# A change to a kernel

A Trainium2 kernel in raw Bass. Each change is traced through the code before it is run; then its result is given, and at the end why.

## The inputs

From the reference program:

~~~python
kernel_name = 'mk_adj_resnorm_d2_adj_128_e488b9'
_drawn_inputs = setup_inputs
def setup_inputs(seed: int = 0):
    np.random.seed(seed)
    _w = jnp.asarray
    def _rec_inputs():
        import jax
        import jax.numpy as jnp
        _gk = jax.random.key(seed)
        x = -0.000929 + 1 * jax.random.normal(jax.random.fold_in(_gk, 1), (8192, 128), jnp.float32)
        _a = jax.random.bernoulli(jax.random.fold_in(_gk, 2), 0.00390625, (8192, 8192))
        _a = jnp.logical_or(_a, jnp.swapaxes(_a, -1, -2))
        _a = jnp.logical_or(_a, jnp.eye(8192, dtype=bool))
        adj = _a.astype(jnp.int32)
        return x, adj
    x, adj = _rec_inputs()
    def _L0_gnn_setup():
        import jax
        import jax.numpy as jnp
        import numpy as np
        from jax import lax
        N = 8192
        F = 128
        CHUNK = 64
        key = jax.random.key(seed)
        kx, ka = jax.random.split(key)
        X = jax.random.normal(kx, (N, F), dtype=jnp.float32)
        adj = jax.random.randint(ka, (N, N), 0, 2, dtype=jnp.int32)
        return {'X': X, 'adj': adj}
    _L0_gnn_all = _L0_gnn_setup()
    _L0_gnn_in = {k: v for k, v in _L0_gnn_all.items() if k in ()}
    del _L0_gnn_all
    def _L1_gnn_setup():
        import jax, jax.numpy as jnp
        import numpy as np
        N = 8192
        IN = 128
        OUT = 128
        THR = 0.0001
        ALPHA = 0.2
        NEG = -1000000000.0
        key = jax.random.key(seed)
        k1, k2, k3, k4 = jax.random.split(key, 4)
        inp = jax.random.normal(k1, (N, IN), jnp.float32)
        W = jax.random.normal(k2, (IN, OUT), jnp.float32) * (1.414 * np.sqrt(2.0 / (IN + OUT)))
        a = jax.random.normal(k3, (2 * OUT, 1), jnp.float32) * (1.414 * np.sqrt(2.0 / (2 * OUT + 1)))
        adj = jax.random.randint(k4, (N, N), 0, 2, jnp.int32)
        return {'input': inp, 'W': W, 'a': a, 'adj': adj, 'M': N}
    _L1_gnn_all = _L1_gnn_setup()
    _L1_gnn_in = {k: v for k, v in _L1_gnn_all.items() if k in ('W', 'a', )}
    del _L1_gnn_all
    return {
        "x": x,
        "adj": adj,
        "L1_gnn_W": _L1_gnn_in["W"],
        "L1_gnn_a": _L1_gnn_in["a"],
    }
def setup_inputs(seed=0):
    import zlib
    import numpy as np
    out = dict(_drawn_inputs(seed))
    spreads = {}
    factors = {}
    for name, (base, spread) in spreads.items():
        noise = np.random.default_rng([zlib.crc32(name.encode()), seed]).standard_normal(out[name].shape)
        drawn = base * np.exp(spread * noise) if base else spread * noise
        out[name] = jnp.asarray(drawn.astype(out[name].dtype))
    for name, factor in factors.items():
        out[name] = (out[name] * factor).astype(out[name].dtype)
    return out
~~~

## The kernel

This version passes the check below. Parts that the changes do not touch are left out, as marked.

~~~python
from contextlib import ExitStack
import concourse.bass as bass
from concourse import mybir
P = 128
ALU = mybir.AluOpType
ACT = mybir.ActivationFunctionType
AX_X = mybir.AxisListType.X
BF16 = mybir.dt.bfloat16
F32 = mybir.dt.float32
I32 = mybir.dt.int32
BJ = P - 1
BLOCKS = 5
GROUPS = 13
NBLK = GROUPS * BLOCKS
GCOLS = BLOCKS * BJ
CHUNK = 512
TILES = CHUNK // P
PICKS = 5
PACK = 3
WORDS = 2
FAR = 3.0e38
BIG = 2.0 ** 96
BAD = -1.0e31
THR = 0.0001
ALPHA = 0.2
EPS = 1e-5
FLOOR = -1.0e38
NO_LOGIT = -1.0e20
TINY = 1.0e-30
FAINT = 2.0 ** -60
def resnorm_graph_kernel(nc, x, adj, W, a, out):
    N, F = x.shape
    OUT = W.shape[1]
    assert F == P and OUT == P
    CHUNKS = N // CHUNK
    START = [min(g * GCOLS, N - GCOLS) for g in range(GROUPS)]
    assert (GROUPS - 1) * GCOLS < N <= GROUPS * GCOLS
    NT = N // P
    TOTAL = CHUNKS * GROUPS
    CU = NBLK
    PIECES = 4
    PW = N // PIECES
    WIDE = 1024
    MAX_SLOTS = TOTAL * BLOCKS * BJ
    two_apart = [g % 3 for g in range(GROUPS - 1)] + [1]
    three_apart = [g % 3 for g in range(GROUPS - 1)] + [3]
    sel_slot = [j % 2 for j in range(CU - 1)] + [2]
    d_dram = nc.dram_tensor("d_scratch", (1, N), F32, kind="Internal").ap()
    pen_dram = nc.dram_tensor("pen_scratch", (N, N), BF16, kind="Internal").ap()
    ctx = ExitStack()
    with ctx:
        def sb(name, shape, dt):
            return ctx.enter_context(nc.sbuf_tensor(name, shape, dt))
        def sem(name):
            return ctx.enter_context(nc.semaphore(name))
# ... lines 56 to 64 left out
        ones_f = sb("ones_f", [P, 1], F32)
        low = sb("low", [P, 1], F32)
        l0 = ExitStack()
        def sb0(name, shape, dt):
            return l0.enter_context(nc.sbuf_tensor(name, shape, dt))
# ... lines 70 to 73 left out
        code = sb0("code", [P, 4, BLOCKS, CHUNK], BF16)
        sel_x = sb0("sel_x", [P, CHUNK], BF16)
        best = sb0("best", [P, BLOCKS, CHUNK], F32)
        pen_o = sb0("pen_o", [P, TILES, GCOLS], BF16)
        rank_w = sb0("rank_w", [P, P], BF16)
        floor_k = sb0("floor_k", [P, P + PICKS], F32)
        code_k = sb0("code_k", [P, P + PICKS], F32)
        counts = sb0("counts", [BLOCKS, CHUNK], BF16)
        picks_f = sb0("picks_f", [BLOCKS, 1], F32)
        packed_f = sb0("packed_f", [BLOCKS, 1], F32)
        words_f = sb0("words_f", [1, WORDS], F32)
        pack_w = sb0("pack_w", [BLOCKS, 1], F32)
        packed_row = sb0("packed_row", [1, WORDS * PACK], F32)
        picks = sb0("picks", [1, 4, WORDS], I32)
        low_g = sb0("low_g", [P, GROUPS, F], F32)
        low_p = sb0("low_p", [P, F], F32)
        low_c = sb0("low_c", [P, 4], F32)
        gone = sb0("gone", [1, 4, F], F32)
        gone_b = sb0("gone_b", [1, 3, F], BF16)
        with nc.sbuf_tensor("sel", [P, 3, BLOCKS, CHUNK], BF16) as sel:
            pass
        m_acc = sb0("m_acc", [P, CHUNK], F32)
        m_max = sb0("m_max", [P, CHUNK], F32)
        m_x = sb0("m_x", [P, TILES, F], F32)
# ... lines 98 to 106 left out
        def sb1(name, shape, dt):
            return l1.enter_context(nc.sbuf_tensor(name, shape, dt))
# ... lines 109 to 127 left out
        ps = ctx.enter_context(nc.psum_tensor("ps", [P, 8, 512], F32))
        ps_g, ps_x, ps_c = ps[:, 0:BLOCKS, :], ps[:, 5, :], ps[:, 6, :]
# ... lines 130 to 151 left out
        code_ready = sem("code_ready")
        groups_done = sem("groups_done")
        counts_moved = sem("counts_moved")
        picks_ready = sem("picks_ready")
        pick_step = sem("pick_step")
        pack_summed = sem("pack_summed")
        packs_moved = sem("packs_moved")
        sel_ready = sem("sel_ready")
        pair_done = [sem("pair_done0"), sem("pair_done1")]
        pair_kept = [sem("pair_kept0"), sem("pair_kept1")]
        solo_done = sem("solo_done")
# ... lines 163 to 165 left out
        x_sel = sem("x_sel")
# ... lines 167 to 203 left out
        MID = 13
        THR_STEPS = 8
        FIN_A, FIN_B = 2, 5
        QT = NT // 4
        RUNS = N // WIDE
        HALF = RUNS // PIECES
        ring = [j % 3 for j in range(RUNS)]
        back = [2, 2] + [3] * (RUNS - 2)
        block = ctx.enter_context(nc.Block())
        def carry(eng):
            eng.sem_inc(waits_carried, 1)
        def read_picks(eng, m, slot):
            carry(eng)
            words = [eng.value_load(picks[:, slot:slot + 1, n], min_val=0, max_val=128 ** PACK - 1)
                     for n in range(WORDS)]
            return [eng.snap((words[q // PACK] >> (7 * (q % PACK))) & 127, min_val=0, max_val=BJ - PICKS)
                    for q in range(BLOCKS)]
        @block.sync
        def _(sp):
            for s, credit in ((groups_done, 1), (picks_ready, 1), (pair_kept[0], 1), (pair_kept[1], 1),
# ... lines 224 to 227 left out
            def load_adj(c, g, t):
                sp.dma_start(adj_i[:, t, :],
                             adj[bass.ds(c * CHUNK + t * P, P), START[g]:START[g] + GCOLS]
                             ).then_inc(adj_loaded[t], 16)
# ... lines 232 to 240 left out
            def move_counts(m, slot):
                sp.wait_ge(code_ready, (m + 1) * BLOCKS)
                sp.wait_ge(picks_ready, m + 1)
                carry(sp)
                sp.dma_start(counts[:, :], code[0:1, slot, :, :]).then_inc(counts_moved, 16)
            def move_packs(m):
                sp.wait_ge(pick_step, 3 * (m + 1))
                carry(sp)
                sp.dma_start(packed_row[:, 0:BLOCKS], packed_f[:, :]).then_inc(packs_moved, 16)
            def keep_pen(c, g, t):
                sp.dma_start(pen_dram[bass.ds(c * CHUNK + t * P, P), START[g]:START[g] + GCOLS], pen_o[:, t, :]
                             ).then_inc(pen_kept[t], 16)
# ... lines 253 to 255 left out
                    load_adj(0, g, t)
                    keep_pen(0, g - 1, t)
            move_counts(0, three_apart[0])
            move_packs(0)
            with sp.Fori(0, CHUNKS) as c:
                nxt = sp.snap((c + 1) & (CHUNKS - 1), min_val=0, max_val=CHUNKS - 1)
                for g in range(GROUPS):
                    m = c * GROUPS + g
                    move_counts(m + 1, three_apart[(g + 1) % GROUPS])
                    for t in range(TILES):
                        sp.wait_ge(pen_made, TILES * (m + 3) + t + 1)
                        carry(sp)
                        load_adj(c if g + 4 < GROUPS else nxt, (g + 4) % GROUPS, t)
                        keep_pen(c if g + 3 < GROUPS else nxt, (g + 3) % GROUPS, t)
                        if t == 1:
                            move_packs(m + 1)
            sp.wait_ge(layer0_done, 1)
            for t in range(TILES):
                sp.wait_ge(adj_loaded[t], 16 * (TOTAL + 4))
            with sp.Fori(0, CHUNKS) as c:
                sp.wait_ge(m_dve, c * MID)
# ... lines 277 to 288 left out
            def load_pen(t, k):
                n = PIECES * t + k
                sp.wait_ge(counted, n + 1)
                carry(sp)
                sp.dma_start(pen[:, k % 2, :], pen_dram[bass.ds(t * P, P), k * PW:(k + 1) * PW]
                             ).then_inc(pen_in[k % 2], 16)
# ... lines 295 to 304 left out
        def _(pool):
            steps = [0]
            def step(ins):
                steps[0] += 1
                ins.then_inc(const_step, 1)
                pool.wait_ge(const_step, steps[0])
            step(pool.memset(adj_b[:, :, :, :, :], 1.0))
            step(pool.memset(ones_f[:, :], 1.0))
            for tile in (ident, identf):
                step(pool.memset(tile[:, :], 0.0))
                step(pool.affine_select(out=tile[:, :], in_=tile[:, :], compare_op=ALU.not_equal,
                                        fill=1.0, base=0, pattern=[[-1, P]], channel_multiplier=1))
            step(pool.memset(rank_w[:, :], 1.0))
            step(pool.affine_select(out=rank_w[:, :], in_=rank_w[:, :], compare_op=ALU.is_gt,
                                    fill=0.0, base=0, pattern=[[1, P]], channel_multiplier=-1))
            step(pool.affine_select(out=rank_w[:, :], in_=rank_w[:, :], compare_op=ALU.not_equal,
                                    fill=128.0, base=0, pattern=[[-1, P]], channel_multiplier=1))
            step(pool.memset(rank_w[:, 0:1], 1.0))
            step(pool.memset(rank_w[0:1, :], 0.0))
            step(pool.memset(rank_w[0:1, 0:1], 128.0))
            step(pool.iota(code_k[:, :], pattern=[[1, P + PICKS]], base=128, channel_multiplier=0,
                           allow_small_or_imprecise_dtypes=True))
            step(pool.memset(floor_k[:, :], 0.0))
            step(pool.tensor_copy(floor_k[0:1, :], code_k[0:1, :]))
            for q in range(BLOCKS):
                step(pool.affine_select(out=pack_w[:, :], in_=ones_f[0:BLOCKS, :] if q == 0 else pack_w[:, :],
                                        compare_op=ALU.not_equal, fill=128.0 ** (q % PACK), base=-q,
                                        pattern=[[-1, 1]], channel_multiplier=1))
            step(pool.memset(packed_row[:, :], 0.0))
            step(pool.memset(big[:, :], BIG))
            pool.memset(half[:, :], BIG / 2).then_inc(const_ready, 1)
            pool.memset(x_all[0:1, :, :], FAR).then_inc(row_clear, 1)
        @block.scalar
        def _(act):
            act.wait_ge(const_ready, 1)
            def convert(m, g, t):
                act.wait_ge(adj_loaded[t], 16 * (m + 1))
                act.activation(adj_b[:, two_apart[g], t, :, 1:P],
                               adj_i[:, t, :].rearrange("p (b j) -> p b j", j=BJ),
                               ACT.Sign).then_inc(converted, 1)
                if not isinstance(m, int) or m > 0:
                    act.wait_ge(pen_kept[t], 16 * m)
                act.activation(pen_o[:, t, :], adj_i[:, t, :], ACT.Relu, bias=big[:, 0:1], scale=-BIG
                               ).then_inc(pen_made, 1)
            def take_transposed(u, j):
                act.wait_ge(t_done, u + 1)
                if not isinstance(u, int) or u > 1:
                    act.wait_ge(rank_done, u if j == 0 else u - 1)
                act.activation(adj_t[:, j % 2, :], ps_t[:, (j % 2) * CHUNK:(j % 2 + 1) * CHUNK], ACT.Square
                               ).then_inc(t_out, 1)
            def take_code(u, g, q):
                act.wait_ge(rank_done, u + 1)
                act.activation(code[:, three_apart[g], q, :], ps_c[:, :], ACT.Copy).then_inc(code_ready, 1)
            for g in range(2):
                for t in range(TILES):
                    convert(g, g, t)
                for q in range(BLOCKS):
                    take_transposed(g * BLOCKS + q, g * BLOCKS + q)
                    take_code(g * BLOCKS + q, g, q)
            for t in range(TILES):
                convert(2, 2, t)
            for g in range(GROUPS):
                blocks = slice(g * BLOCKS, (g + 1) * BLOCKS)
                act.wait_ge(x_loaded[g], 16)
                act.wait_ge(row_clear, 1)
                act.activation(parts[:, 0, blocks, :], x_all[:, blocks, :], ACT.Copy).then_inc(hi_ready, 1)
                act.wait_ge(rest_ready, g + 1)
                act.activation(parts[:, 1, blocks, :], x_all[:, blocks, :], ACT.Copy).then_inc(mid_ready, 1)
# ... lines 373 to 387 left out
                        if k == 0:
                            act.wait_ge(groups_done, m + 1)
                        take_code(b + 2 * BLOCKS, ga, k)
            act.wait_ge(layer0_done, 1)
            with act.Fori(0, CHUNKS) as c:
                act.wait_ge(m_turned, c + 1)
                act.activation(m_max[:, :], ps_a[:, :], ACT.Copy).then_inc(m_maxout, 1)
                act.wait_ge(m_dve, MID * c + 7)
                act.activation(m_st[:, 4, :], m_st[:, 3, :], ACT.Sqrt).then_inc(m_std, 1)
# ... lines 397 to 404 left out
            def bend(t, par):
                act.wait_ge(turned, RUNS * t + RUNS)
                act.activation(wts[:, par, N - PW:N], dcol[:, N - PW:N], ACT.Relu,
                               bias=s_all[:, bass.ds(t, 1)], scale=1.0 - ALPHA).then_inc(bent_ready, 1)
            def count(t, par, k):
                act.wait_ge(logit_ready, PIECES * t + k + 1)
                act.activation(pen[:, k % 2, :], wts[:, par, k * PW:(k + 1) * PW], ACT.Sign, bias=half[:, 0:1],
                               accum_out=cnt4[:, par, k:k + 1]).then_inc(counted, 1)
            def exps(t, par, k):
                w = wts[:, par, k * PW:(k + 1) * PW]
                act.wait_ge(shift_ready, t + 1)
                act.wait_ge(counted, PIECES * t + k + 3)
                act.activation(w, w, ACT.Exp, bias=col[:, par, 2:3],
                               accum_out=sum4[:, par, k:k + 1]).then_inc(exp_done, 1)
            def take_turned(t, j):
                J = RUNS * t + j
                act.wait_ge(turned, J + 1 + 2 * RUNS)
                act.wait_ge(mixed, J + 1)
                act.activation(wT[:, j % 2, :], ps[:, 2 * ring[j]:2 * ring[j] + 2, :].rearrange("p a b -> p (a b)"),
                               ACT.Copy).then_inc(turned_out, 1)
            def elu(t):
                act.wait_ge(fin_step, (FIN_A + FIN_B) * t + FIN_A)
                act.activation(t_p[:, :], t_e[:, :], ACT.Exp).then_inc(elu_exp, 1)
# ... lines 428 to 477 left out
        def _(pe):
            pe.wait_ge(const_ready, 1)
            def transposes(u, m, g, q):
                j = g * BLOCKS + q
                if q == 0:
                    pe.wait_ge(converted, TILES * (m + 1))
                if not isinstance(u, int) or u > 1:
                    pe.wait_ge(t_out, u if j == 0 else u - 1)
                h = (j % 2) * CHUNK
                for t in range(TILES):
                    last = pe.transpose(ps_t[:, h + t * P:h + (t + 1) * P], adj_b[:, two_apart[g], t, q, :], ident[:, :])
                last.then_inc(t_done, 1)
            def ranks(u, g, q):
                j = g * BLOCKS + q
                pe.wait_ge(t_out, u + 1)
                if not isinstance(u, int) or u > 0:
                    pe.wait_ge(code_ready, u)
                pe.matmul(ps_c[:, :], rank_w[:, :], adj_t[:, j % 2, :], start=True, stop=True
                          ).then_inc(rank_done, 1)
            slots = pe.alloc_register("pe_slots")
            pe.reg_mov(slots, 0)
            def gather(dst, blk, picked):
                for part in range(3):
                    last = pe.matmul(dst, parts[:, part, blk, :], picked, start=(part == 0), stop=(part == 2))
                return last
            def gather_extra(slot, blk):
                pe.wait_ge(x_sel, slot + 1)
                gather(ps_x[:, :], blk, sel_x[:, :]).then_inc(x_gathered, 1)
# ... lines 506 to 514 left out
            with pe.Fori(0, CHUNKS) as c:
                for g in range(GROUPS):
                    m = c * GROUPS + g
                    ga = (g + 2) % GROUPS
                    pe.wait_ge(picks_ready, m + 2)
                    extras = read_picks(pe, m, three_apart[g])
                    for k in range(PICKS):
                        j = g * BLOCKS + k
                        b = c * CU + j
                        transposes(b + 2 * BLOCKS, m + 2, ga, k)
                        pe.wait_ge(sel_ready, b + 1)
                        for p in range(2):
                            pe.wait_ge(pair_kept[p], b + 1)
                            for q in (2 * p, 2 * p + 1):
                                last = gather(ps_g[:, q, :], g * BLOCKS + q, sel[:, sel_slot[j], q, :])
                            last.then_inc(pair_done[p], 1)
                        ranks(b + 2 * BLOCKS, ga, k)
                        pe.wait_ge(solo_kept, b + 1)
                        gather(ps_g[:, 4, :], g * BLOCKS + 4, sel[:, sel_slot[j], 4, :]).then_inc(solo_done, 1)
                        with pe.If(extras[k] > 0):
                            base = pe.snap(slots, min_val=0, max_val=MAX_SLOTS)
                            with pe.Fori(0, extras[k]) as e:
                                gather_extra(base + e, g * BLOCKS + k)
                            pe.reg_add(slots, slots, extras[k])
            with pe.Fori(0, CHUNKS) as c:
                pe.wait_ge(w_loaded, 32)
                pe.wait_ge(m_taken, c + 1)
# ... lines 542 to 562 left out
            def turn(t, par, j):
                pe.wait_ge(thr_done, PIECES * t + j // HALF + 1)
                pe.wait_ge(turned_out, RUNS * t + j - back[j] + 3)
                for i in range(WIDE // P):
                    b = WIDE // P * j + i
                    last = pe.transpose(ps[:, 2 * ring[j] + i // 4, (i % 4) * P:(i % 4 + 1) * P],
                                        wts[:, par, b * P:(b + 1) * P], identf[:, :])
                last.then_inc(turned, 1)
            def mix(t, par, j):
                pe.wait_ge(turned_out, RUNS * t + j + 3)
                for i in range(WIDE // P):
                    b = WIDE // P * j + i
                    last = pe.matmul(po[par], wT[:, j % 2, i * P:(i + 1) * P], hid[:, b, :],
                                     start=(b == 0), stop=(b == NT - 1))
                last.then_inc(mixed, 1)
# ... lines 578 to 586 left out
        def _(dve):
# ... lines 588 to 629 left out
            for part in (0, 2):
                dve.tensor_copy(parts[0:1, part, :, :], gone_b[:, part, :].unsqueeze(1).broadcast_to([1, NBLK, F])
                                ).then_inc(gone_ready, 1)
            def pick_counts(m):
                dve.wait_ge(counts_moved, 16 * (m + 1))
                dve.tensor_reduce(picks_f[:, :], counts[:, :], AX_X, ALU.max).then_inc(pick_step, 1)
                dve.wait_ge(pick_step, 3 * m + 1)
                dve.tensor_scalar(packed_f[:, :], picks_f[:, :], -128.0 - PICKS, 0.0,
                                  ALU.add, ALU.max).then_inc(pick_step, 1)
                dve.wait_ge(pick_step, 3 * m + 2)
                dve.tensor_tensor(packed_f[:, :], packed_f[:, :], pack_w[:, :], ALU.mult
                                  ).then_inc(pick_step, 1)
            def pack_counts(m, slot):
                dve.wait_ge(packs_moved, 16 * (m + 1))
                dve.tensor_reduce(words_f[:, :], packed_row[:, :].rearrange("p (l k) -> p l k", k=PACK),
                                  AX_X, ALU.add).then_inc(pack_summed, 1)
                dve.wait_ge(pack_summed, m + 1)
                dve.tensor_scalar(picks[:, slot, :], words_f[:, :], 0.0, None, ALU.add
                                  ).then_inc(picks_ready, 1)
            slots = dve.alloc_register("dve_slots")
            dve.reg_mov(slots, 0)
            def select(b, j):
                g, k = divmod(j, PICKS)
                if k == 0:
                    dve.wait_ge(code_ready, b + BLOCKS)
                if not isinstance(b, int):
                    dve.wait_ge(solo_done, b - 1)
                dve.tensor_scalar(sel[:, sel_slot[j], :, :], code[:, three_apart[g], :, :], floor_k[:, k:k + 1],
                                  128.0 + k, ALU.max, ALU.is_equal).then_inc(sel_ready, 1)
            def keep_pair(b, j, c, p):
                dve.wait_ge(pair_done[p], b + 1)
                acc, got = best[:, 2 * p:2 * p + 2, :], ps_g[:, 2 * p:2 * p + 2, :]
                if j == 0:
                    dve.wait_ge(maxima_kept, c + 1)
                    dve.tensor_copy(acc, got).then_inc(pair_kept[p], 1)
                else:
                    dve.wait_ge(pair_kept[p], b + 1)
                    dve.tensor_tensor(acc, acc, got, ALU.max).then_inc(pair_kept[p], 1)
            def keep_solo(b, j, c):
                dve.wait_ge(solo_done, b + 1)
                if j == 0:
                    dve.tensor_copy(best[:, 4, :], ps_g[:, 4, :]).then_inc(solo_kept, 1)
                else:
                    dve.wait_ge(solo_kept, b + 1)
                    dve.tensor_tensor(best[:, 4, :], best[:, 4, :], ps_g[:, 4, :], ALU.max).then_inc(solo_kept, 1)
            def select_extra(slot, q, k):
                dve.tensor_scalar(sel_x[:, :], code[:, slot, q, :],
                                  floor_k[:, bass.ds(k + PICKS, 1)], code_k[:, bass.ds(k + PICKS, 1)],
                                  ALU.max, ALU.is_equal).then_inc(x_sel, 1)
            def keep_extra(slot, b):
                dve.wait_ge(x_gathered, slot + 1)
                dve.wait_ge(pair_kept[0], b + 2)
                dve.tensor_tensor(best[:, 0, :], best[:, 0, :], ps_x[:, :], ALU.max).then_inc(x_maxed, 1)
                dve.wait_ge(x_maxed, slot + 1)
                carry(dve)
            pick_counts(0)
            pack_counts(0, three_apart[0])
            select(0, 0)
            with dve.Fori(0, CHUNKS) as c:
                for g in range(GROUPS):
                    m = c * GROUPS + g
                    dve.wait_ge(picks_ready, m + 2)
                    extras = read_picks(dve, m, three_apart[g])
                    for k in range(PICKS):
                        j = g * BLOCKS + k
                        b = c * CU + j
                        with dve.If(extras[k] > 0):
                            select_extra(three_apart[g], k, 0)
                        keep_pair(b, j, c, 0)
                        select(b + 1, (j + 1) % CU)
                        keep_pair(b, j, c, 1)
                        keep_solo(b, j, c)
                        with dve.If(extras[k] > 0):
                            base = dve.snap(slots, min_val=0, max_val=MAX_SLOTS)
                            keep_extra(base, b)
                            with dve.If(extras[k] > 1):
                                with dve.Fori(1, extras[k]) as e:
                                    select_extra(three_apart[g], k, e)
                                    keep_extra(base + e, b)
                            dve.reg_add(slots, slots, extras[k])
                        if k == 1:
                            pick_counts(m + 1)
                        if k == 3:
                            pack_counts(m + 1, three_apart[(g + 1) % GROUPS])
                    dve.sem_inc(groups_done, 1)
                for p in range(2):
                    dve.wait_ge(pair_kept[p], (c + 1) * CU + 1)
                dve.tensor_tensor(best[:, 0:2, :], best[:, 0:2, :], best[:, 2:4, :], ALU.max).then_inc(maxima_step, 1)
                dve.wait_ge(maxima_step, 2 * c + 1)
# ... lines 719 to 721 left out
                dve.tensor_tensor(nodes[:, bass.ds(c * CHUNK, CHUNK)], best[:, 0, :], best[:, 4, :], ALU.max
                                  ).then_inc(maxima_kept, 1)
            dve.wait_ge(maxima_kept, CHUNKS + 1)
            dve.wait_ge(sel_ready, TOTAL * BLOCKS + 1)
            dve.sem_inc(layer0_done, 1)
            with dve.Fori(0, CHUNKS) as c:
                done = [0]
                def step(ins):
                    done[0] += 1
                    ins.then_inc(m_dve, 1)
                    dve.wait_ge(m_dve, MID * c + done[0])
                def per_row(stat):
                    return m_st[:, stat, :].unsqueeze(2).broadcast_to([P, TILES, F])
# ... lines 735 to 781 left out
            def shift(t, par):
                dve.wait_ge(logit_ready, PIECES * (t + 1))
                dve.tensor_reduce(col[:, par, 0:1], dmax4[:, par, :], AX_X, ALU.max).then_inc(dmax_ready, 1)
                dve.wait_ge(dmax_ready, t + 1)
                dve.tensor_scalar(col[:, par, 2:3], col[:, par, 0:1], NO_LOGIT, -1.0, ALU.max, ALU.mult
                                  ).then_inc(shift_ready, 1)
            def row_step(t, n, ins):
                ins.then_inc(thr_step, 1)
                dve.wait_ge(thr_step, THR_STEPS * t + n)
            def totals(t, par):
                dve.wait_ge(exp_done, PIECES * (t + 1))
                row_step(t, 1, dve.tensor_reduce(col[:, par, 3:4], sum4[:, par, :], AX_X, ALU.add))
                row_step(t, 2, dve.tensor_scalar(col[:, par, 4:5], col[:, par, 3:4], TINY, THR, ALU.max, ALU.mult))
            def threshold(par, k):
                w = wts[:, par, k * PW:(k + 1) * PW]
                dve.scalar_tensor_tensor(w, w, col[:, par, 4:5], w, ALU.is_ge, ALU.mult).then_inc(thr_done, 1)
            def factor(t, par):
                def cl(n):
                    return col[:, par, n:n + 1]
                row_step(t, 3, dve.tensor_scalar(cl(3), cl(3), TINY, None, ALU.max))
                row_step(t, 4, dve.reciprocal(cl(5), cl(3)))
                row_step(t, 5, dve.scalar_tensor_tensor(cl(6), cl(5), THR, cl(5), ALU.is_gt, ALU.mult))
                dve.wait_ge(counted, PIECES * (t + 1) + 2)
                row_step(t, 6, dve.tensor_reduce(cl(7), cnt4[:, par, :], AX_X, ALU.add))
                row_step(t, 7, dve.tensor_scalar(cl(9), cl(7), 0.5, 0.5 * N, ALU.mult, ALU.add))
                row_step(t, 8, dve.tensor_tensor(cl(8), cl(6), cl(9), ALU.mult))
                assert THR_STEPS == 8
            def finish_a(t, par):
                s = (FIN_A + FIN_B) * t
                dve.wait_ge(mixed, RUNS * (t + 1) + 2)
                dve.scalar_tensor_tensor(t_y[:, :], ps[:, 6 + par, 0:OUT], col[:, par, 8:9], hid[:, t, :],
                                         ALU.mult, ALU.add).then_inc(fin_step, 1)
                dve.wait_ge(fin_step, s + 1)
                dve.tensor_scalar(t_e[:, :], t_y[:, :], 0.0, None, ALU.min).then_inc(fin_step, 1)
# ... lines 816 to 818 left out
                def step(ins):
                    done[0] += 1
                    ins.then_inc(fin_step, 1)
                    dve.wait_ge(fin_step, (FIN_A + FIN_B) * t + done[0])
# ... lines 823 to 879 left out
_INS = ["x", "adj", "L1_gnn_W", "L1_gnn_a"]
def kernel(**inputs):
# ... lines 882 to 886 left out
    for name in _INS:
        a = _np.ascontiguousarray(inputs[name])
        arrays[f"in_{name}"] = a
        args.append(nc.dram_tensor(f"in_{name}", a.shape, mybir.dt.from_np(a.dtype), kind="ExternalInput").ap())
    shape = inputs["x"].shape
    args.append(nc.dram_tensor("out_x", shape, F32, kind="ExternalOutput").ap())
# ... lines 893 to 896 left out
~~~

## The check

Each version is built for the chip and then run in the instruction-level simulator with its race detector on. The run must end, and the outputs must be finite and agree with the reference within bounds. A version can fail by a data race, a semaphore race, a deadlock, NaN or inf, wrong values, a read of memory that it has not written, or a refusal by the build. The simulator fills memory that was never written with NaN and refuses most reads of bytes that still belong to an earlier tile. The race detector takes semaphore waits and drains, with what follows from them, as order. Queue order serves between TensorE's matmuls and transposes, except in the row-tile case below; on another engine it does not order a compute instruction's write after an earlier compute instruction's read, whatever the distance. It also counts as data races, when nothing orders them, two engines on one PSUM bank and 32-partition quadrant, reads included; two matmuls from different row tiles of one tiling mode into one bank and quadrant; and two Pool instructions in which different Q7 cores both read or both write the same 16 partitions, the cores being counted from each operand's start partition. A wait on an engine's compute instruction covers its earlier compute instructions. Most reads of SBUF or PSUM bytes last written under another tensor's name are refused, padding included.

## Change 1, to the kernel above

~~~diff
--- before.py
+++ after.py
@@ -16,8 +16,8 @@
 CHUNK = 512
 TILES = CHUNK // P
 PICKS = 5
-PACK = 3
-WORDS = 2
+FIELD = 4
+MOST = 2 ** FIELD - 1
 FAR = 3.0e38
 BIG = 2.0 ** 96
 BAD = -1.0e31
@@ -44,7 +44,7 @@
     MAX_SLOTS = TOTAL * BLOCKS * BJ
     two_apart = [g % 3 for g in range(GROUPS - 1)] + [1]
     three_apart = [g % 3 for g in range(GROUPS - 1)] + [3]
-    sel_slot = [j % 2 for j in range(CU - 1)] + [2]
+    RANKS = PICKS - 1
     d_dram = nc.dram_tensor("d_scratch", (1, N), F32, kind="Internal").ap()
     pen_dram = nc.dram_tensor("pen_scratch", (N, N), BF16, kind="Internal").ap()
     ctx = ExitStack()
@@ -76,22 +76,23 @@
         best = sb0("best", [P, BLOCKS, CHUNK], F32)
         pen_o = sb0("pen_o", [P, TILES, GCOLS], BF16)
         rank_w = sb0("rank_w", [P, P], BF16)
-        floor_k = sb0("floor_k", [P, P + PICKS], F32)
+        cap_k = sb0("cap_k", [P, P + PICKS], F32)
         code_k = sb0("code_k", [P, P + PICKS], F32)
         counts = sb0("counts", [BLOCKS, CHUNK], BF16)
-        picks_f = sb0("picks_f", [BLOCKS, 1], F32)
-        packed_f = sb0("packed_f", [BLOCKS, 1], F32)
-        words_f = sb0("words_f", [1, WORDS], F32)
-        pack_w = sb0("pack_w", [BLOCKS, 1], F32)
-        packed_row = sb0("packed_row", [1, WORDS * PACK], F32)
-        picks = sb0("picks", [1, 4, WORDS], I32)
+        excess = sb0("excess", [BLOCKS, CHUNK], BF16)
+        excess_sum = sb0("excess_sum", [BLOCKS, 1], F32)
+        field = sb0("field", [BLOCKS, 1], F32)
+        field_w = sb0("field_w", [BLOCKS, 2], F32)
+        field_row = sb0("field_row", [1, BLOCKS], F32)
+        edge = sb0("edge", [P, 2], F32)
+        picks = sb0("picks", [1, 4, 1], I32)
         low_g = sb0("low_g", [P, GROUPS, F], F32)
         low_p = sb0("low_p", [P, F], F32)
         low_c = sb0("low_c", [P, 4], F32)
         gone = sb0("gone", [1, 4, F], F32)
         gone_b = sb0("gone_b", [1, 3, F], BF16)
-        with nc.sbuf_tensor("sel", [P, 3, BLOCKS, CHUNK], BF16) as sel:
-            pass
+        with nc.sbuf_tensor("sel_all", [P, 4 + RANKS, BLOCKS, CHUNK], BF16) as sel_all:
+            first, sel = sel_all[:, 0:4, :, :], sel_all[:, 4:4 + RANKS, :, :]
         m_acc = sb0("m_acc", [P, CHUNK], F32)
         m_max = sb0("m_max", [P, CHUNK], F32)
         m_x = sb0("m_x", [P, TILES, F], F32)
@@ -153,9 +154,10 @@
         groups_done = sem("groups_done")
         counts_moved = sem("counts_moved")
         picks_ready = sem("picks_ready")
-        pick_step = sem("pick_step")
-        pack_summed = sem("pack_summed")
-        packs_moved = sem("packs_moved")
+        excess_summed = sem("excess_summed")
+        fields_made = sem("fields_made")
+        fields_moved = sem("fields_moved")
+        first_ready = sem("first_ready")
         sel_ready = sem("sel_ready")
         pair_done = [sem("pair_done0"), sem("pair_done1")]
         pair_kept = [sem("pair_kept0"), sem("pair_kept1")]
@@ -212,12 +214,14 @@
         block = ctx.enter_context(nc.Block())
         def carry(eng):
             eng.sem_inc(waits_carried, 1)
-        def read_picks(eng, m, slot):
+        def read_picks(eng, slot):
             carry(eng)
-            words = [eng.value_load(picks[:, slot:slot + 1, n], min_val=0, max_val=128 ** PACK - 1)
-                     for n in range(WORDS)]
-            return [eng.snap((words[q // PACK] >> (7 * (q % PACK))) & 127, min_val=0, max_val=BJ - PICKS)
-                    for q in range(BLOCKS)]
+            return eng.value_load(picks[:, slot:slot + 1, 0], min_val=0, max_val=2 ** (FIELD * BLOCKS) - 1)
+        def left_of(eng, word, q):
+            return eng.snap((word >> (FIELD * q)) & MOST, min_val=0, max_val=MOST)
+        def rounds_of(eng, left):
+            short = eng.snap(MOST - left, min_val=0, max_val=MOST)
+            return eng.snap(short + ((short + 1) >> FIELD) * (BJ - PICKS - MOST), min_val=0, max_val=BJ - PICKS)
         @block.sync
         def _(sp):
             for s, credit in ((groups_done, 1), (picks_ready, 1), (pair_kept[0], 1), (pair_kept[1], 1),
@@ -243,10 +247,10 @@
                 sp.wait_ge(picks_ready, m + 1)
                 carry(sp)
                 sp.dma_start(counts[:, :], code[0:1, slot, :, :]).then_inc(counts_moved, 16)
-            def move_packs(m):
-                sp.wait_ge(pick_step, 3 * (m + 1))
+            def move_fields(m):
+                sp.wait_ge(fields_made, m + 1)
                 carry(sp)
-                sp.dma_start(packed_row[:, 0:BLOCKS], packed_f[:, :]).then_inc(packs_moved, 16)
+                sp.dma_start(field_row[:, :], field[:, :]).then_inc(fields_moved, 16)
             def keep_pen(c, g, t):
                 sp.dma_start(pen_dram[bass.ds(c * CHUNK + t * P, P), START[g]:START[g] + GCOLS], pen_o[:, t, :]
                              ).then_inc(pen_kept[t], 16)
@@ -256,7 +260,7 @@
                     load_adj(0, g, t)
                     keep_pen(0, g - 1, t)
             move_counts(0, three_apart[0])
-            move_packs(0)
+            move_fields(0)
             with sp.Fori(0, CHUNKS) as c:
                 nxt = sp.snap((c + 1) & (CHUNKS - 1), min_val=0, max_val=CHUNKS - 1)
                 for g in range(GROUPS):
@@ -268,7 +272,7 @@
                         load_adj(c if g + 4 < GROUPS else nxt, (g + 4) % GROUPS, t)
                         keep_pen(c if g + 3 < GROUPS else nxt, (g + 3) % GROUPS, t)
                         if t == 1:
-                            move_packs(m + 1)
+                            move_fields(m + 1)
             sp.wait_ge(layer0_done, 1)
             for t in range(TILES):
                 sp.wait_ge(adj_loaded[t], 16 * (TOTAL + 4))
@@ -314,23 +318,26 @@
                 step(pool.memset(tile[:, :], 0.0))
                 step(pool.affine_select(out=tile[:, :], in_=tile[:, :], compare_op=ALU.not_equal,
                                         fill=1.0, base=0, pattern=[[-1, P]], channel_multiplier=1))
-            step(pool.memset(rank_w[:, :], 1.0))
+            step(pool.memset(rank_w[:, :], -1.0))
             step(pool.affine_select(out=rank_w[:, :], in_=rank_w[:, :], compare_op=ALU.is_gt,
                                     fill=0.0, base=0, pattern=[[1, P]], channel_multiplier=-1))
             step(pool.affine_select(out=rank_w[:, :], in_=rank_w[:, :], compare_op=ALU.not_equal,
                                     fill=128.0, base=0, pattern=[[-1, P]], channel_multiplier=1))
-            step(pool.memset(rank_w[:, 0:1], 1.0))
+            step(pool.memset(rank_w[:, 0:1], -1.0))
             step(pool.memset(rank_w[0:1, :], 0.0))
             step(pool.memset(rank_w[0:1, 0:1], 128.0))
-            step(pool.iota(code_k[:, :], pattern=[[1, P + PICKS]], base=128, channel_multiplier=0,
+            step(pool.iota(code_k[:, :], pattern=[[-1, P + PICKS]], base=128, channel_multiplier=0,
                            allow_small_or_imprecise_dtypes=True))
-            step(pool.memset(floor_k[:, :], 0.0))
-            step(pool.tensor_copy(floor_k[0:1, :], code_k[0:1, :]))
-            for q in range(BLOCKS):
-                step(pool.affine_select(out=pack_w[:, :], in_=ones_f[0:BLOCKS, :] if q == 0 else pack_w[:, :],
-                                        compare_op=ALU.not_equal, fill=128.0 ** (q % PACK), base=-q,
-                                        pattern=[[-1, 1]], channel_multiplier=1))
-            step(pool.memset(packed_row[:, :], 0.0))
+            step(pool.memset(cap_k[:, :], 256.0))
+            step(pool.tensor_copy(cap_k[0:1, :], code_k[0:1, :]))
+            for n, scale in enumerate((-1.0, float(MOST))):
+                for q in range(BLOCKS):
+                    step(pool.affine_select(out=field_w[:, n:n + 1], in_=field_w[:, n:n + 1] if q else
+                                            ones_f[0:BLOCKS, :], compare_op=ALU.not_equal,
+                                            fill=scale * 2.0 ** (FIELD * q), base=-q, pattern=[[-1, 1]],
+                                            channel_multiplier=1))
+            step(pool.memset(edge[:, 0:1], -127.0))
+            step(pool.memset(edge[:, 1:2], 128.0 - PICKS))
             step(pool.memset(big[:, :], BIG))
             pool.memset(half[:, :], BIG / 2).then_inc(const_ready, 1)
             pool.memset(x_all[0:1, :, :], FAR).then_inc(row_clear, 1)
@@ -355,12 +362,25 @@
             def take_code(u, g, q):
                 act.wait_ge(rank_done, u + 1)
                 act.activation(code[:, three_apart[g], q, :], ps_c[:, :], ACT.Copy).then_inc(code_ready, 1)
+                act.activation(first[:, three_apart[g], q, :], ps_c[:, :], ACT.Relu, bias=edge[:, 0:1]
+                               ).then_inc(first_ready, 1)
+            def sum_excess(m):
+                act.wait_ge(counts_moved, 16 * (m + 1))
+                act.activation(excess[:, :], counts[:, :], ACT.Relu, bias=edge[0:BLOCKS, 1:2], scale=-1.0,
+                               accum_out=excess_sum[:, :]).then_inc(excess_summed, 1)
+            def make_fields(m):
+                act.wait_ge(excess_summed, m + 1)
+                carry(act)
+                act.activation(field[:, :], excess_sum[:, :], ACT.Relu, bias=field_w[:, 1:2], scale=field_w[:, 0:1]
+                               ).then_inc(fields_made, 1)
             for g in range(2):
                 for t in range(TILES):
                     convert(g, g, t)
                 for q in range(BLOCKS):
                     take_transposed(g * BLOCKS + q, g * BLOCKS + q)
                     take_code(g * BLOCKS + q, g, q)
+            sum_excess(0)
+            make_fields(0)
             for t in range(TILES):
                 convert(2, 2, t)
             for g in range(GROUPS):
@@ -388,6 +408,9 @@
                         if k == 0:
                             act.wait_ge(groups_done, m + 1)
                         take_code(b + 2 * BLOCKS, ga, k)
+                        if k == 1:
+                            sum_excess(m + 1)
+                            make_fields(m + 1)
             act.wait_ge(layer0_done, 1)
             with act.Fori(0, CHUNKS) as c:
                 act.wait_ge(m_turned, c + 1)
@@ -492,6 +515,7 @@
                 pe.wait_ge(t_out, u + 1)
                 if not isinstance(u, int) or u > 0:
                     pe.wait_ge(code_ready, u)
+                    pe.wait_ge(first_ready, u)
                 pe.matmul(ps_c[:, :], rank_w[:, :], adj_t[:, j % 2, :], start=True, stop=True
                           ).then_inc(rank_done, 1)
             slots = pe.alloc_register("pe_slots")
@@ -517,25 +541,32 @@
                     m = c * GROUPS + g
                     ga = (g + 2) % GROUPS
                     pe.wait_ge(picks_ready, m + 2)
-                    extras = read_picks(pe, m, three_apart[g])
+                    word = read_picks(pe, three_apart[g])
                     for k in range(PICKS):
                         j = g * BLOCKS + k
                         b = c * CU + j
                         transposes(b + 2 * BLOCKS, m + 2, ga, k)
-                        pe.wait_ge(sel_ready, b + 1)
+                        if k == 0:
+                            pe.wait_ge(first_ready, (m + 1) * BLOCKS)
+                            picked = first[:, three_apart[g], :, :]
+                        else:
+                            pe.wait_ge(sel_ready, m * RANKS + k)
+                            picked = sel[:, k - 1, :, :]
                         for p in range(2):
                             pe.wait_ge(pair_kept[p], b + 1)
                             for q in (2 * p, 2 * p + 1):
-                                last = gather(ps_g[:, q, :], g * BLOCKS + q, sel[:, sel_slot[j], q, :])
+                                last = gather(ps_g[:, q, :], g * BLOCKS + q, picked[:, q, :])
                             last.then_inc(pair_done[p], 1)
                         ranks(b + 2 * BLOCKS, ga, k)
                         pe.wait_ge(solo_kept, b + 1)
-                        gather(ps_g[:, 4, :], g * BLOCKS + 4, sel[:, sel_slot[j], 4, :]).then_inc(solo_done, 1)
-                        with pe.If(extras[k] > 0):
+                        gather(ps_g[:, 4, :], g * BLOCKS + 4, picked[:, 4, :]).then_inc(solo_done, 1)
+                        left = left_of(pe, word, k)
+                        with pe.If(left < MOST):
+                            rounds = rounds_of(pe, left)
                             base = pe.snap(slots, min_val=0, max_val=MAX_SLOTS)
-                            with pe.Fori(0, extras[k]) as e:
+                            with pe.Fori(0, rounds) as e:
                                 gather_extra(base + e, g * BLOCKS + k)
-                            pe.reg_add(slots, slots, extras[k])
+                            pe.reg_add(slots, slots, rounds)
             with pe.Fori(0, CHUNKS) as c:
                 pe.wait_ge(w_loaded, 32)
                 pe.wait_ge(m_taken, c + 1)
@@ -630,32 +661,16 @@
             for part in (0, 2):
                 dve.tensor_copy(parts[0:1, part, :, :], gone_b[:, part, :].unsqueeze(1).broadcast_to([1, NBLK, F])
                                 ).then_inc(gone_ready, 1)
-            def pick_counts(m):
-                dve.wait_ge(counts_moved, 16 * (m + 1))
-                dve.tensor_reduce(picks_f[:, :], counts[:, :], AX_X, ALU.max).then_inc(pick_step, 1)
-                dve.wait_ge(pick_step, 3 * m + 1)
-                dve.tensor_scalar(packed_f[:, :], picks_f[:, :], -128.0 - PICKS, 0.0,
-                                  ALU.add, ALU.max).then_inc(pick_step, 1)
-                dve.wait_ge(pick_step, 3 * m + 2)
-                dve.tensor_tensor(packed_f[:, :], packed_f[:, :], pack_w[:, :], ALU.mult
-                                  ).then_inc(pick_step, 1)
-            def pack_counts(m, slot):
-                dve.wait_ge(packs_moved, 16 * (m + 1))
-                dve.tensor_reduce(words_f[:, :], packed_row[:, :].rearrange("p (l k) -> p l k", k=PACK),
-                                  AX_X, ALU.add).then_inc(pack_summed, 1)
-                dve.wait_ge(pack_summed, m + 1)
-                dve.tensor_scalar(picks[:, slot, :], words_f[:, :], 0.0, None, ALU.add
-                                  ).then_inc(picks_ready, 1)
+            def pack_fields(m, slot):
+                dve.wait_ge(fields_moved, 16 * (m + 1))
+                dve.tensor_reduce(picks[:, slot, :], field_row[:, :], AX_X, ALU.add).then_inc(picks_ready, 1)
             slots = dve.alloc_register("dve_slots")
             dve.reg_mov(slots, 0)
-            def select(b, j):
-                g, k = divmod(j, PICKS)
-                if k == 0:
-                    dve.wait_ge(code_ready, b + BLOCKS)
-                if not isinstance(b, int):
-                    dve.wait_ge(solo_done, b - 1)
-                dve.tensor_scalar(sel[:, sel_slot[j], :, :], code[:, three_apart[g], :, :], floor_k[:, k:k + 1],
-                                  128.0 + k, ALU.max, ALU.is_equal).then_inc(sel_ready, 1)
+            def select(m, g, k):
+                if k == 1:
+                    dve.wait_ge(code_ready, (m + 1) * BLOCKS)
+                dve.tensor_scalar(sel[:, k - 1, :, :], code[:, three_apart[g], :, :], cap_k[:, k:k + 1],
+                                  128.0 - k, ALU.min, ALU.is_equal).then_inc(sel_ready, 1)
             def keep_pair(b, j, c, p):
                 dve.wait_ge(pair_done[p], b + 1)
                 acc, got = best[:, 2 * p:2 * p + 2, :], ps_g[:, 2 * p:2 * p + 2, :]
@@ -674,43 +689,45 @@
                     dve.tensor_tensor(best[:, 4, :], best[:, 4, :], ps_g[:, 4, :], ALU.max).then_inc(solo_kept, 1)
             def select_extra(slot, q, k):
                 dve.tensor_scalar(sel_x[:, :], code[:, slot, q, :],
-                                  floor_k[:, bass.ds(k + PICKS, 1)], code_k[:, bass.ds(k + PICKS, 1)],
-                                  ALU.max, ALU.is_equal).then_inc(x_sel, 1)
+                                  cap_k[:, bass.ds(k + PICKS, 1)], code_k[:, bass.ds(k + PICKS, 1)],
+                                  ALU.min, ALU.is_equal).then_inc(x_sel, 1)
             def keep_extra(slot, b):
                 dve.wait_ge(x_gathered, slot + 1)
                 dve.wait_ge(pair_kept[0], b + 2)
                 dve.tensor_tensor(best[:, 0, :], best[:, 0, :], ps_x[:, :], ALU.max).then_inc(x_maxed, 1)
                 dve.wait_ge(x_maxed, slot + 1)
                 carry(dve)
-            pick_counts(0)
-            pack_counts(0, three_apart[0])
-            select(0, 0)
+            pack_fields(0, three_apart[0])
+            select(0, 0, 1)
             with dve.Fori(0, CHUNKS) as c:
                 for g in range(GROUPS):
                     m = c * GROUPS + g
                     dve.wait_ge(picks_ready, m + 2)
-                    extras = read_picks(dve, m, three_apart[g])
+                    word = read_picks(dve, three_apart[g])
                     for k in range(PICKS):
                         j = g * BLOCKS + k
                         b = c * CU + j
-                        with dve.If(extras[k] > 0):
+                        left = left_of(dve, word, k)
+                        with dve.If(left < MOST):
                             select_extra(three_apart[g], k, 0)
                         keep_pair(b, j, c, 0)
-                        select(b + 1, (j + 1) % CU)
+                        if k + 2 < PICKS:
+                            select(m, g, k + 2)
+                        if k == PICKS - 1:
+                            select(m + 1, (g + 1) % GROUPS, 1)
                         keep_pair(b, j, c, 1)
                         keep_solo(b, j, c)
-                        with dve.If(extras[k] > 0):
+                        with dve.If(left < MOST):
+                            rounds = rounds_of(dve, left)
                             base = dve.snap(slots, min_val=0, max_val=MAX_SLOTS)
                             keep_extra(base, b)
-                            with dve.If(extras[k] > 1):
-                                with dve.Fori(1, extras[k]) as e:
+                            with dve.If(rounds > 1):
+                                with dve.Fori(1, rounds) as e:
                                     select_extra(three_apart[g], k, e)
                                     keep_extra(base + e, b)
-                            dve.reg_add(slots, slots, extras[k])
-                        if k == 1:
-                            pick_counts(m + 1)
+                            dve.reg_add(slots, slots, rounds)
                         if k == 3:
-                            pack_counts(m + 1, three_apart[(g + 1) % GROUPS])
+                            pack_fields(m + 1, three_apart[(g + 1) % GROUPS])
                     dve.sem_inc(groups_done, 1)
                 for p in range(2):
                     dve.wait_ge(pair_kept[p], (c + 1) * CU + 1)
@@ -722,7 +739,7 @@
                 dve.tensor_tensor(nodes[:, bass.ds(c * CHUNK, CHUNK)], best[:, 0, :], best[:, 4, :], ALU.max
                                   ).then_inc(maxima_kept, 1)
             dve.wait_ge(maxima_kept, CHUNKS + 1)
-            dve.wait_ge(sel_ready, TOTAL * BLOCKS + 1)
+            dve.wait_ge(sel_ready, TOTAL * RANKS + 1)
             dve.sem_inc(layer0_done, 1)
             with dve.Fori(0, CHUNKS) as c:
                 done = [0]
~~~

### Trace

1. Hunks, in order.
- Constants: PACK and WORDS give way to FIELD=4 and MOST=15. `sel_slot` goes, RANKS=4 comes.
- Buffers: `cap_k`, `excess`, `excess_sum`, `field`, `field_w`, `field_row`, `edge`, and a one-word `picks`. `sel_all` has 4 `first` slots and 4 `sel` slots.
- Semaphores: `excess_summed`, `fields_made`, `fields_moved`, `first_ready`.
- Helpers: `read_picks`, `left_of`, `rounds_of`.
- SP: `move_packs` becomes `move_fields`, in the prologue and at t == 1.
- Pool: signs in `rank_w`, descending `code_k`, plus `cap_k`, `field_w` and `edge`.
- ACT: `take_code` also writes `first`. `sum_excess` and `make_fields` are called in the prologue and at k == 1.
- PE: an extra wait in `ranks`, picks from `first` or `sel`, and rounds from `left`.
- DVE: the pick and pack chain shrinks to `pack_fields`. `select` now covers ranks 1 to 4, and the final wait on `sel_ready` becomes TOTAL*RANKS+1.

2. Is the new code arithmetic right? For row m > 0, code = 128*adj - (neighbours before it), so rank k gives 128-k. Row 0 is 128-count. `cap_k` row 0 is 128-k, so min equals 128-k exactly when count <= k. Other rows are capped at 256, which changes nothing. Non-neighbours give values <= 0 and match no 128-k for k up to 126. `first` = Relu(code-127) is 1 at 128 and 0 otherwise, which is rank 0 for both row kinds. The integers are exact in bf16. The values hold.

3. Are the fields right? `sum_excess` computes Relu(123-(128-count)) = Relu(count-5), summed over 512 columns. `make_fields` gives 16^q * Relu(15-sum). The five fields add to at most 1048575, below 2^24. `left` = 15 gives no rounds. `left` = 10 gives short = 5 and 5 rounds. `left` = 0 gives 15+1*(122-15) = 122 rounds. The sum is at least the maximum, so the rounds suffice, and surplus rounds select row 0 as before. `field_w` is written on all five rows by Pool before `const_ready`, since q = 0 copies from `ones_f`. `pack_fields` adds straight into an int32 output. The Trainium skill does not say whether the builder objects, so a small doubt stays.

4. Is `ps_c` reused too soon? ACT reads it twice, for `code` and `first`, and PE waits `code_ready` and `first_ready` >= u before the next `ranks`. That closes it.

5. Does a `first` slot get overwritten while PE reads it? At group m, ACT waits `groups_done` >= m+1, which with the credit means group m-1 has ended, and its `keep_solo` has waited on PE. Slots by group are 0,1,2,...,2,3. Group 0 of the next chunk writes slot 0, last used by group 9, while g = 11 runs. Group 1 takes slot 1, last used by group 10, while g = 12 runs. These are ordered.

6. `sel[k-1]` for k = 1 is rewritten at k = 4 after `keep_pair(…, 0)` of k = 4. PE's `pair_done[0]` of k = 4 follows all gathers of k = 1, so the write is ordered. For ranks 2, 3 and 4 the previous reads belong to the previous group, closed by this group's `pair_done[0]`.

7. Steady state of the new ACT wait. In group m at k == 1, ACT waits `counts_moved` >= 16(m+2). SP issues `move_counts(m+1)` at the top of its group m, before the `pen_made` waits of that group. It needs `code_ready` (m+2)*5, supplied by ACT in group m-1, and `picks_ready` m+2, from DVE's `pack_fields(m)` in group m-1. To get there SP has finished group m-1, whose last wait is `pen_made` >= 4(m+2)+4, i.e. `convert(m+2)`. ACT's loop converts are in its loop over c and g, partly left out; by the buffer depth that tile work belongs to group m-1. No cycle shows there.

8. Reuse of `excess_sum`, `field` and `field_row`. `counts_moved` of m+1 follows `picks_ready` of m, then `fields_moved` of m, then `fields_made` of m. All three buffers are covered transitively.

9. The prologue: does the same wait have a supplier? ACT's new order is: for g = 0, 1: `convert`, `take_transposed`, `take_code`. Then come `sum_excess(0)` and `make_fields(0)`, and only then `for t in range(TILES): convert(2, 2, t)`. `sum_excess(0)` begins with `act.wait_ge(counts_moved, 16 * (m + 1))`, so 16 with m = 0. The sole increment is the DMA of `move_counts(0, three_apart[0])` on SP. In SP's program this follows the nested loop ending in `load_adj(0, g, t)` and `keep_pen(0, g - 1, t)`.

10. How far does that SP loop run? The loop header and its wait are in unprinted lines, but printed counts pin the range.
- The first period (c = 0, g = 0) loads group 4 and keeps group 3 after `pen_made` >= 13.
- SP's closing wait is `adj_loaded[t]` >= 16*(TOTAL+4), so four groups, 0 to 3, are loaded before the period.
- `convert(3)` waits `pen_kept[t]` >= 48, so three keeps (groups 0, 1 and 2) precede it.
- The period's first keep itself needs `convert(3)`, so it cannot supply the third.

Hence the prologue reaches g = 3, with `load_adj(0, 3, t)` and `keep_pen(0, 2, t)` before `move_counts(0)`.

11. Can these two be issued without `convert(2, 2, t)`? `keep_pen(0, 2, t)` reads `pen_o[:, t, :]`, which only `convert(2, 2, t)` fills for group 2. `load_adj(0, 3, t)` overwrites `adj_i[:, t, :]`, which holds group 2 until that convert has read it. `adj_i` and `pen_o` have one slot per t. In a passing kernel this must be held by a wait equal to `pen_made` >= 4*2+t+1 = 9 for t = 0, the form the period prints as `TILES * (m + 3) + t + 1`. The Trainium skill's DMA page says DMA engines do not wait on semaphores; the issuing sequencer does, so SP's whole stream stops there.

12. Values at the stop. After groups 0 and 1, `pen_made` = 8. ACT stands at `counts_moved` >= 16 with the value 0. SP stands before `load_adj(0, 3, 0)` needing `pen_made` = 9, whose increment lies behind ACT's wait. Each waits on the other. Before the change, `counts_moved` was waited on by DVE in `pick_counts(0)`, and ACT went on to `convert(2, 2, t)` freely, so this cycle is new.

13. Does anything else free it? Pool only sets constants, PE waits on `low_step`, and DVE waits on `hi_ready`, which ACT raises only after `sum_excess(0)`. None increments `counts_moved` or `pen_made`.

14. Remaining places: `first` shares bytes with `m_acc` and later tensors. ACT's very last `first` write (index 1049) is not covered by PE's wait on 1049, and what lies on those bytes is left out. The space total cannot be formed from the printed tensors.

15. Weighing: the int32 reduce, space and the overlay are only possible faults. The cycle between ACT's `sum_excess(0)` and SP's prologue is met on every schedule in the first microseconds. The forecast is a hang in the prologue.

Verdict before the run: it deadlocks (chance of passing: 6 in 100).

### Result

The version was refused by the build.

~~~text
ValueError: Not accumulating in float32! This might be a precision bug. Fix or silence `with nc.allow_low_precision(reason=...):`
  line 910, in kernel: resnorm_graph_kernel(nc, *args)
  line 617, in resnorm_graph_kernel: @block.vector
  line 700, in _: pack_fields(0, three_apart[0])
  line 666, in pack_fields: dve.tensor_reduce(picks[:, slot, :], field_row[:, :], AX_X, ALU.add).then_inc(picks_ready, 1)
~~~

## Trying a fix

Step 3 named the doubtful int32 sum. "Not accumulating in float32!" at line 666, reached from line 700, refuses `picks` as the output of `tensor_reduce`. A float32 sum, a wait and a conversion are needed. Steps 9 to 12's likely prologue cycle and step 14's uncovered last `first` write are mended too.

~~~diff
--- before.py
+++ after.py
@@ -85,4 +85,5 @@
         field_w = sb0("field_w", [BLOCKS, 2], F32)
         field_row = sb0("field_row", [1, BLOCKS], F32)
+        word_f = sb0("word_f", [1, 1], F32)
         edge = sb0("edge", [P, 2], F32)
         picks = sb0("picks", [1, 4, 1], I32)
@@ -159,4 +160,5 @@
         fields_moved = sem("fields_moved")
         first_ready = sem("first_ready")
+        word_summed = sem("word_summed")
         sel_ready = sem("sel_ready")
         pair_done = [sem("pair_done0"), sem("pair_done1")]
@@ -380,8 +382,8 @@
                     take_transposed(g * BLOCKS + q, g * BLOCKS + q)
                     take_code(g * BLOCKS + q, g, q)
+            for t in range(TILES):
+                convert(2, 2, t)
             sum_excess(0)
             make_fields(0)
-            for t in range(TILES):
-                convert(2, 2, t)
             for g in range(GROUPS):
                 blocks = slice(g * BLOCKS, (g + 1) * BLOCKS)
@@ -664,5 +666,7 @@
             def pack_fields(m, slot):
                 dve.wait_ge(fields_moved, 16 * (m + 1))
-                dve.tensor_reduce(picks[:, slot, :], field_row[:, :], AX_X, ALU.add).then_inc(picks_ready, 1)
+                dve.tensor_reduce(word_f[:, :], field_row[:, :], AX_X, ALU.add).then_inc(word_summed, 1)
+                dve.wait_ge(word_summed, m + 1)
+                dve.tensor_scalar(picks[:, slot, :], word_f[:, :], 0.0, None, ALU.add).then_inc(picks_ready, 1)
             slots = dve.alloc_register("dve_slots")
             dve.reg_mov(slots, 0)
@@ -741,4 +745,5 @@
             dve.wait_ge(maxima_kept, CHUNKS + 1)
             dve.wait_ge(sel_ready, TOTAL * RANKS + 1)
+            dve.wait_ge(first_ready, (TOTAL + 2) * BLOCKS)
             dve.sem_inc(layer0_done, 1)
             with dve.Fori(0, CHUNKS) as c:
~~~

`word_f` holds at most 1048575 exactly, and `picks_ready` of group m precedes the next `fields_moved`, so its reuse is ordered. With `convert(2, 2, t)` first, SP can issue `move_counts(0)`. The last wait expects 1050, which ACT supplies before it needs `layer0_done`. One more semaphore and a small tensor are added. The larger `sel_all` and the unprinted ACT loop remain the main risks, as the run has not yet simulated anything. Chance of passing: 73 in 100.

The patched version ran through, but was refused by a rule of the check.

~~~text
negative_wait: it waits on a semaphore against a negative constant, or a register that may be negative, for which a chip waits for ever: leave such a wait out: ['DVE_tmp_10017', 'DVE_tmp_10065', 'DVE_tmp_10104', 'DVE_tmp_10155', 'DVE_tmp_10194', 'DVE_tmp_10233', 'DVE_tmp_10272', 'DVE_tmp_10311', 'DVE_tmp_10350', 'DVE_tmp_10388', 'DVE_tmp_10427', 'DVE_tmp_104
loaded_wait: it waits on a semaphore against a value that is loaded from memory and that nothing bounds; a chip waits for ever on a negative one: load it with value_load(min_val=, max_val=), which asserts them, or wait against max(value, 0): ['DVE_tmp_10017', 'DVE_tmp_10065', 'DVE_tmp_10104', 'DVE_tmp_10155', 'DVE_tmp_10194', 'DVE_tmp_10233', 'DVE_tmp_10272', 'DVE_tmp_10311', 'DVE_tmp_10350', 'DVE_tmp_10388', 'DVE_tmp_10427', 'DVE_tmp_104
~~~

### A second try, on top of the first

The run shows that the first fault is gone: the first try's patch held, the version ran through, and a fault that it hid now shows. Both lists are cut. They name DVE registers in semaphore waits that may be negative and come from memory unbounded. `keep_extra` waits for `x_gathered` at `slot + 1`; `slot` comes from `slots`, to which `rounds` is added. Before the change the addend was a masked field, `& 127`. Now `rounds_of` starts with `MOST - left`, and its snap bounds likely prove nothing to the rule; PE has the same form before `x_sel`. The addend must be non-negative by its own arithmetic. Each field is at most 15, so 1048575 minus the word turns all five fields into 15 minus themselves without a borrow, and registers need no subtraction.

~~~diff
--- before.py
+++ after.py
@@ -223,6 +223,5 @@
             return eng.snap((word >> (FIELD * q)) & MOST, min_val=0, max_val=MOST)
         def rounds_of(eng, left):
-            short = eng.snap(MOST - left, min_val=0, max_val=MOST)
-            return eng.snap(short + ((short + 1) >> FIELD) * (BJ - PICKS - MOST), min_val=0, max_val=BJ - PICKS)
+            return eng.snap((left + ((left + 1) >> FIELD) * (BJ - PICKS - MOST)) & 127, min_val=0, max_val=BJ - PICKS)
         @block.sync
         def _(sp):
@@ -564,5 +563,5 @@
                         gather(ps_g[:, 4, :], g * BLOCKS + 4, picked[:, 4, :]).then_inc(solo_done, 1)
                         left = left_of(pe, word, k)
-                        with pe.If(left < MOST):
+                        with pe.If(left > 0):
                             rounds = rounds_of(pe, left)
                             base = pe.snap(slots, min_val=0, max_val=MAX_SLOTS)
@@ -668,5 +667,6 @@
                 dve.tensor_reduce(word_f[:, :], field_row[:, :], AX_X, ALU.add).then_inc(word_summed, 1)
                 dve.wait_ge(word_summed, m + 1)
-                dve.tensor_scalar(picks[:, slot, :], word_f[:, :], 0.0, None, ALU.add).then_inc(picks_ready, 1)
+                dve.tensor_scalar(picks[:, slot, :], word_f[:, :], -1.0, 2.0 ** (FIELD * BLOCKS) - 1.0,
+                                  ALU.mult, ALU.add).then_inc(picks_ready, 1)
             slots = dve.alloc_register("dve_slots")
             dve.reg_mov(slots, 0)
@@ -713,5 +713,5 @@
                         b = c * CU + j
                         left = left_of(dve, word, k)
-                        with dve.If(left < MOST):
+                        with dve.If(left > 0):
                             select_extra(three_apart[g], k, 0)
                         keep_pair(b, j, c, 0)
@@ -722,5 +722,5 @@
                         keep_pair(b, j, c, 1)
                         keep_solo(b, j, c)
-                        with dve.If(left < MOST):
+                        with dve.If(left > 0):
                             rounds = rounds_of(dve, left)
                             base = dve.snap(slots, min_val=0, max_val=MAX_SLOTS)
~~~

`left` is now the masked shortfall, 0 to 15. A value of 0 skips the rounds, 5 gives 5 and 15 gives 122, on PE and DVE alike. All word values stay below 2^24, so the complement is exact, and `& 127` alters no count up to 122. Semaphores and buffers stay as they ran. The risk is that the rule cannot follow the multiplication, or that the mask is simplified away. Chance of passing: 80 in 100.

The patched version passed the check.

The run confirms that the patched version passes; it was not run on a chip. The float32 sum cures the refusal for the check. Masked `left` kept `MOST - left` within 0 to 15, so the second patch makes a true bound provable and changes no count: it only quiets the rule, and removes no wait against a negative value. `& 127` was not tested alone. Moving `convert(2, 2, t)` rests on left-out lines, and the wait on `first_ready` may be extra order.

## Why change 1 failed

An add-reduction has to write float32 unless `nc.allow_low_precision` silences the rule, and the rule goes by the output's dtype, not by the values. The original kernel was protected by an F32 `words_f` between the add and the conversion into `picks`.

The second rule asks that a register in a semaphore wait be shown non-negative, and bounded if it comes from memory. The original kernel met it with masked fields, added up without a subtraction. Change 1 put `MOST - left` in `rounds_of` before `slots`, on which the waits depend. The lists name only temporary registers, so this source is inferred from the code and from the run that passed without the subtraction and with a last mask.

On a chip. The build refuses this version, so no program exists and nothing reaches a chip.

The trace in hindsight. Step 3 saw the deciding line, that `pack_fields` "adds straight into an int32 output", but left only "a small doubt". That the sum stays below 2^24 does not answer a check on dtypes. The removed F32 `words_f` was a hint to weigh the doubt more heavily.

Step 15 ranked the int32 reduce as only possible and placed the prologue hang first, although a builder's check fires before any simulated instruction.

Step 3 also found the round counts right, which they are, but did not ask whether a rule could prove them non-negative once they pass through `MOST - left` into a wait.

The cycle of steps 9 to 13 was never run. It is likely real, since the printed counts call for `convert(2, 2, t)` before SP reaches `move_counts(0, three_apart[0])`, but SP's prologue waits are left out. The patched version avoids it by converting first.

To carry over. For an add-reduction, and above all when a change merges it with a conversion, check the dtype of the reduction's output against the builder's float32 accumulation check, whatever the exactness of the values. When a loaded value reaches a semaphore wait, check that the bounds of its `value_load` and the arithmetic after it show it to be non-negative, or wait against its maximum with 0, as the message offers. Settle such checks before ranking faults that only a run could meet.
